# A change to a kernel

A Trainium2 kernel in Tile. Each change is traced through the code before it is run; then its result is given, and at the end why.

## The inputs

From the reference program:

~~~python
kernel_name = 'mk_conv_seq_d2_conv_nchw512_ba0c9a'
def setup_inputs(seed: int = 0):
    np.random.seed(seed)
    _w = jnp.asarray
    def _rec_inputs():
        import jax
        import jax.numpy as jnp
        _gk = jax.random.key(seed)
        x = -0.0003929 + 0.9999 * jax.random.normal(jax.random.fold_in(_gk, 1), (8, 512, 64, 64), jnp.float32)
        return x
    x = _rec_inputs()
    def _L0_conv_setup():
        import jax, jax.numpy as jnp
        import numpy as np
        B, C, H, W = (8, 512, 64, 64)
        K = 8
        def conv1x1(x, w, b):
            return jnp.einsum('bchw,oc->bohw', x, w) + b[None, :, None, None]
        def maxpool2x2(x):
            b, c, h, w = x.shape
            return x.reshape(b, c, h // 2, 2, w // 2, 2).max(axis=(3, 5))
        key = jax.random.key(seed)
        ks = jax.random.split(key, 9)
        Cqk, Cv = (C // K, C // 2)
        sc = lambda fan_in: 1.0 / np.sqrt(fan_in)
        return {'x': jax.random.normal(ks[0], (B, C, H, W), jnp.float32), 'Wf': jax.random.normal(ks[1], (Cqk, C), jnp.float32) * sc(C), 'bf': jnp.zeros((Cqk,), jnp.float32), 'Wg': jax.random.normal(ks[2], (Cqk, C), jnp.float32) * sc(C), 'bg': jnp.zeros((Cqk,), jnp.float32), 'Wh': jax.random.normal(ks[3], (Cv, C), jnp.float32) * sc(C), 'bh': jnp.zeros((Cv,), jnp.float32), 'Wv': jax.random.normal(ks[4], (C, Cv), jnp.float32) * sc(Cv), 'bv': jnp.zeros((C,), jnp.float32), 'gamma': jnp.float32(0.5)}
    _L0_conv_all = _L0_conv_setup()
    _L0_conv_in = {k: v for k, v in _L0_conv_all.items() if k in ('Wf', 'bf', 'Wg', 'bg', 'Wh', 'bh', 'Wv', 'bv', 'gamma', )}
    del _L0_conv_all
    def _L1_conv_setup():
        import jax, jax.numpy as jnp
        import numpy as np
        PARAM = 10.0
        EPS = 1e-10
        def delu(x):
            return PARAM * jax.nn.relu(x) + jnp.exp(PARAM * jnp.minimum(x, 0.0))
        key = jax.random.key(seed)
        ks = jax.random.split(key, 8)
        B, C, H, W = (8, 512, 64, 64)
        d = C // 8
        x = jax.random.normal(ks[0], (B, C, H, W), dtype=jnp.float32)
        wq = jax.random.normal(ks[1], (d, C), dtype=jnp.float32) * 0.02
        bq = jnp.zeros((d,), dtype=jnp.float32)
        wk = jax.random.normal(ks[2], (d, C), dtype=jnp.float32) * 0.02
        bk = jnp.zeros((d,), dtype=jnp.float32)
        wv = jax.random.normal(ks[3], (C, C), dtype=jnp.float32) * 0.02
        bv = jnp.zeros((C,), dtype=jnp.float32)
        gamma = jnp.zeros((1,), dtype=jnp.float32) + 0.5
        return {'x': x, 'wq': wq, 'bq': bq, 'wk': wk, 'bk': bk, 'wv': wv, 'bv': bv, 'gamma': gamma}
    _L1_conv_all = _L1_conv_setup()
    _L1_conv_in = {k: v for k, v in _L1_conv_all.items() if k in ('wq', 'bq', 'wk', 'bk', 'wv', 'bv', 'gamma', )}
    del _L1_conv_all
    return {
        "x": x,
        "L0_conv_Wf": _L0_conv_in["Wf"],
        "L0_conv_bf": _L0_conv_in["bf"],
        "L0_conv_Wg": _L0_conv_in["Wg"],
        "L0_conv_bg": _L0_conv_in["bg"],
        "L0_conv_Wh": _L0_conv_in["Wh"],
        "L0_conv_bh": _L0_conv_in["bh"],
        "L0_conv_Wv": _L0_conv_in["Wv"],
        "L0_conv_bv": _L0_conv_in["bv"],
        "L0_conv_gamma": _L0_conv_in["gamma"],
        "L1_conv_wq": _L1_conv_in["wq"],
        "L1_conv_bq": _L1_conv_in["bq"],
        "L1_conv_wk": _L1_conv_in["wk"],
        "L1_conv_bk": _L1_conv_in["bk"],
        "L1_conv_wv": _L1_conv_in["wv"],
        "L1_conv_bv": _L1_conv_in["bv"],
        "L1_conv_gamma": _L1_conv_in["gamma"],
    }
~~~

## The kernel

This version passes the check below. Parts that the changes do not touch are left out, as marked.

~~~python
from contextlib import ExitStack
import concourse.bass as bass
import concourse.tile as tile
from concourse import mybir
from concourse._compat import with_exitstack
from concourse.masks import make_identity
F32 = mybir.dt.float32
U16 = mybir.dt.uint16
AF = mybir.ActivationFunctionType
ALU = mybir.AluOpType
AX = mybir.AxisListType
PARAM = 10.0
EPS = 1e-10
P = 128
QP = 32
CH = 512
SAFE = 1e27
@with_exitstack
def tile_two_attention_blocks(
    ctx: ExitStack,
    tc: tile.TileContext,
    x: bass.AP,
# ... lines 23 to 39 left out
):
    nc = tc.nc
    B, C, H, W = x.shape
    N = H * W
    D = WfT.shape[1]
    CV = WhT.shape[1]
    KT = C // P
    VT = CV // P
    NCHUNK = N // CH
    M = N // 4
    MT = M // P
    NT = CH // P
    TOTAL = B * NCHUNK
    HN = CH // 2
# ... lines 54 to 56 left out
    const = ctx.enter_context(tc.tile_pool(name="const", bufs=1))
    w_fg = const.tile([P, KT, 2 * D], F32, name="w_fg")
    nc.scalar.dma_start(out=w_fg[:, :, 0:D], in_=WfT.rearrange("(k p) o -> p k o", p=P))
    nc.scalar.dma_start(out=w_fg[:, :, D : 2 * D], in_=WgT.rearrange("(k p) o -> p k o", p=P))
    w_h = const.tile([P, KT, CV], F32, name="w_h")
    nc.scalar.dma_start(out=w_h, in_=WhT.rearrange("(k p) o -> p k o", p=P))
    b_fg = const.tile([P, 1], F32, name="b_fg")
    nc.scalar.dma_start(out=b_fg[0:D], in_=bf.rearrange("(p o) -> p o", o=1))
    nc.scalar.dma_start(out=b_fg[D : 2 * D], in_=bg.rearrange("(p o) -> p o", o=1))
    b_h = const.tile([P, VT], F32, name="b_h")
    nc.scalar.dma_start(out=b_h, in_=bh.rearrange("(k p) -> p k", p=P))
    w_v = const.tile([P, VT, C], F32, name="w_v")
    b_v0 = const.tile([P, KT], F32, name="b_v0")
    g0 = const.tile([P, 1], F32, name="g0")
    w_kqk = const.tile([P, KT, 3 * D], F32, name="w_kqk")
    b_kq = const.tile([P, 2], F32, name="b_kq")
    b_v1 = const.tile([P, C], F32, name="b_v1")
    g1 = const.tile([P, 1], F32, name="g1")
    ident = const.tile([P, P], F32, name="ident")
    make_identity(nc, ident)
    two = const.tile([P, D], F32, name="two")
    nc.gpsimd.tensor_tensor(two, ident[:, 0:D], ident[:, D : 2 * D], ALU.add)
    ones = const.tile([P, P], F32, name="ones")
    nc.gpsimd.memset(ones, 1.0)
    kk = const.tile([P, CH], F32, name="kk")
    kb = const.tile([P, P], F32, name="kb")
    nc.gpsimd.memset(kb, 0.0)
    gb_v0 = const.tile([P, KT], F32, name="gb_v0")
    b10_kq = const.tile([P, 2], F32, name="b10_kq")
    def winograd_weights(name, a11, a12, a21, a22, shape):
        t = const.tile([P, 4] + shape, F32, name=name)
        s1, s2, s3, s4 = (t[:, i] for i in range(4))
        def form():
            nc.vector.tensor_tensor(s1, a21, a22, ALU.add)
            nc.vector.tensor_tensor(s2, s1, a11, ALU.subtract)
            nc.vector.tensor_tensor(s3, a11, a21, ALU.subtract)
            nc.vector.tensor_tensor(s4, a12, s2, ALU.subtract)
        return {1: a11, 2: a12, 3: s4, 4: a22, 5: s1, 6: s2, 7: s3}, form
# ... lines 95 to 117 left out
    def prepare_late():
        nc.vector.tensor_scalar(gb_v0, b_v0, g0, None, ALU.mult)
        nc.vector.tensor_scalar(w_v, w_v, g0, None, ALU.mult)
        form_w_v7()
        nc.vector.tensor_scalar(b10_kq, b_kq, PARAM, None, ALU.mult)
        nc.vector.tensor_scalar(b_v1, b_v1, g1, None, ALU.mult)
    chk = const.tile([P, 2, TOTAL], F32, name="chk")
    def half(e):
        return slice(e * D, (e + 1) * D)
    def run(ctx, general):
        xa = ctx.enter_context(tc.tile_pool(name="xa", bufs=1))
        xb = ctx.enter_context(tc.tile_pool(name="xb", bufs=1))
        yc = ctx.enter_context(tc.tile_pool(name="yc", bufs=2))
        image = ctx.enter_context(tc.tile_pool(name="image", bufs=2))
        fpool = ctx.enter_context(tc.tile_pool(name="fpool", bufs=9))
        qpool = ctx.enter_context(tc.tile_pool(name="qpool", bufs=5))
        work1 = ctx.enter_context(tc.tile_pool(name="work1", bufs=1))
        work = ctx.enter_context(tc.tile_pool(name="work", bufs=2))
        temp = ctx.enter_context(tc.tile_pool(name="temp", bufs=7))
        turned = ctx.enter_context(tc.tile_pool(name="turned", bufs=1))
        small = ctx.enter_context(tc.tile_pool(name="small", bufs=4))
        rows = ctx.enter_context(tc.tile_pool(name="rows", bufs=2, space=bass.MemoryType.DRAM))
        psum = ctx.enter_context(tc.tile_pool(name="psum", bufs=8, space=bass.MemoryType.PSUM))
        def bank(name):
            return psum.tile([P, CH], F32, tag="m", name=name)
        def scratch(name):
            return temp.tile([P, CH], F32, tag="t", name=name)
        def blocks(name, tag):
            return work1.tile([P, 4, HN], F32, tag=tag, name=name)
        LEAD = NCHUNK + 1
        x_a, x_b = {}, {}
        def load_a(a):
            b, j = divmod(a, NCHUNK)
            if a == LEAD - 2:
                x_a[a] = xb.tile([P, KT, CH], F32, tag="xb", name=f"xa_{a}")
            elif a < LEAD - 2 and a % 3 < 2:
                if a == 0:
                    x_a["early"] = work1.tile([P, 2, KT, CH], F32, tag="E", name="x_early")
                x_a[a] = x_a["early"][:, a % 3]
            else:
                x_a[a] = xa.tile([P, KT, CH], F32, tag="xa", name=f"xa_{a}")
            if a == 0:
                for k in range(KT):
                    nc.sync.dma_start(out=x_a[a][:, k, :], in_=xr[b, :, k, bass.ts(j, CH)])
            else:
                if a == 1:
                    nc.gpsimd.tensor_copy(x_a[a][0:1, 0, 0:1], w_fg[0:1, 0, 2 * D - 1 : 2 * D])
                nc.sync.dma_start(out=x_a[a], in_=xr[b, :, :, bass.ts(j, CH)])
        def waits(s):
            return TOTAL - NCHUNK <= s < TOTAL - 1
        def load_b(s):
            b, j = divmod(s, NCHUNK)
            if waits(s - 1) and s % 2:
                x_b[s] = xa.tile([P, KT, CH], F32, tag="xa", name=f"xb_{s}")
            else:
                x_b[s] = xb.tile([P, KT, CH], F32, tag="xb", name=f"xb_{s}")
            nc.sync.dma_start(out=x_b[s], in_=xr[b, :, :, bass.ts(j, CH)])
        st = {}
        fgs, fs, vps = {}, {}, {}
        th, hs, es, sums, totals, rq, rtots, te, os_, to = ({} for _ in range(10))
        pxs, x_last, stored, late = [], {}, {}, {}
        kTs, xTs, pks, qq, halves, turned_halves = ({} for _ in range(6))
        def pool(dst, src):
            nc.vector.tensor_reduce(
                dst.rearrange("p (a b) -> p a b", b=W // 2),
                src.rearrange("p (a r b c) -> p a b r c", r=2, b=W // 2, c=2),
                AX.XY, ALU.max,
            )
        def image_of(a):
            b, j = divmod(a, NCHUNK)
            if j == 0 and b not in st:
                st[b] = {
                    "g": image.tile([P, MT // 2, P], F32, tag="g", name=f"g_{b}"),
                    "vT": image.tile([P, MT, CV], F32, tag="vT", name=f"vT_{b}"),
                    "ks": image.tile([P, NCHUNK], F32, tag="ks", name=f"ks_{b}"),
                    "G": image.tile([P, C], F32, tag="G", name=f"G_{b}"),
                }
            return st[b]
        def a_fg(a, at, t, t_f):
            j = a % NCHUNK
            def product():
                fg = fgs[a] = bank(f"fg_{a}")
                for k in range(KT):
                    nc.tensor.matmul(
                        fg, w_fg[:, k, :], x_a[a][:, k, :], start=(k == 0), stop=(k == KT - 1)
                    )
            def out_g():
                gp = work1.tile([P, P], F32, tag="gp", name=f"gp_{a}")
                pool(gp[D : 2 * D, :], fgs[a][D : 2 * D, :])
                nc.vector.tensor_scalar(
                    image_of(a)["g"][half(j % 2), j // 2, :], gp[D : 2 * D, :], b_fg[D : 2 * D],
                    None, ALU.add,
                )
            def out_f():
                fg = fgs[a]
                f = fs[a] = fpool.tile([P, CH], F32, tag="f", name=f"f_{a}")
                for e in range(2):
                    nc.scalar.activation(f[half(e)], fg[0:D], AF.Identity, bias=b_fg[0:D])
            at(t, product)
            at(t_f, out_f)
            at(t + 3.5, out_g)
        def a_h(a, at, t_sums, t, t_out_3, t_pool):
            hk = KT // 2
            def sums_of_x():
                b11, b12, b21, b22 = (
                    x_a[a][:, bass.ts(i, hk), bass.ts(j, HN)] for i in range(2) for j in range(2)
                )
                ta, tb = blocks(f"tha_{a}", "T2"), blocks(f"thb_{a}", "T3")
                t1, t2, t3, t4 = (u[:, bass.ts(i, hk), :] for u in (ta, tb) for i in range(2))
                nc.gpsimd.tensor_tensor(t1, b12, b11, ALU.subtract)
                nc.gpsimd.tensor_tensor(t2, b22, t1, ALU.subtract)
                nc.gpsimd.tensor_tensor(t3, b22, b12, ALU.subtract)
                nc.gpsimd.tensor_tensor(t4, t2, b21, ALU.subtract)
                th[a] = {1: b11, 2: b21, 3: b22, 4: t4, 5: t1, 6: t2, 7: t3}
            m = {}
            def product(i):
                m[i] = bank(f"H{i}_{a}")[:, 0:HN]
                for k in range(hk):
                    nc.tensor.matmul(
                        m[i], w_h7[i][:, k, :], th[a][i][:, k, :], start=(k == 0), stop=(k == hk - 1)
                    )
            def copy_1():
                u = m["m1"] = scratch(f"h1_{a}")
                nc.scalar.copy(u[:, 0:HN], m[1])
            def out_1():
                h = hs[a] = blocks(f"h_{a}", "T4").rearrange("p (v j) n -> p v (j n)", v=VT)
                nc.vector.tensor_tensor(h[:, 0, 0:HN], m["m1"][:, 0:HN], m[2], ALU.add)
            def out_2():
                h, u, w = hs[a], m["m1"], scratch(f"h2_{a}")
                u2, u3 = u[:, HN:CH], w[:, 0:HN]
                nc.vector.tensor_tensor(u2, u[:, 0:HN], m[6], ALU.add)
                nc.vector.tensor_tensor(h[:, 0, HN:CH], u2, m[5], ALU.add)
                nc.vector.tensor_tensor(h[:, 0, HN:CH], h[:, 0, HN:CH], m[3], ALU.add)
                m["u2"], m["u3"] = u2, u3
            def out_3():
                h, u2, u3 = hs[a], m["u2"], m["u3"]
                nc.vector.tensor_tensor(u3, u2, m[7], ALU.add)
                nc.vector.tensor_tensor(h[:, 1, HN:CH], u3, m[5], ALU.add)
                nc.vector.tensor_tensor(h[:, 1, 0:HN], u3, m[4], ALU.subtract)
            def out_pool():
                vp = vps[a] = work1.tile([P, VT, P], F32, tag="vp", name=f"vp_{a}")
                for v in range(VT):
                    pool(vp[:, v, :], hs[a][:, v, :])
            at(t_sums, sums_of_x)
            for i, n in ((1, 0), (2, 2), (3, 3), (6, 5), (5, 6), (7, 7), (4, 8)):
                at(t + 0.86 * n, product, i)
            at(t + 2.0, copy_1)
            at(t + 4.45, out_1)
            at(t + 6.1, out_2)
            at(t_out_3, out_3)
            at(t_pool, out_pool)
        def bias_v(a):
            for v in range(VT):
                vp = vps[a][:, v, :]
                nc.scalar.activation(vp, vp, AF.Identity, bias=b_h[:, v : v + 1])
        def split_v(a):
            w = work1.tile([P, 2, CH], U16, tag="w0", name=f"wv_{a}").rearrange("p h n -> p (h n)")
            w = halves["v", a] = w[:, 0 : 2 * CV]
            w = w.rearrange("p (h v n) -> p h v n", h=2, v=VT)
            nc.scalar.copy(w, vps[a].bitcast(U16).rearrange("p v (n h) -> p h v n", h=2))
        def turn_v(a):
            u = work1.tile([P, 2 * NT, P], U16, tag="u0", name=f"uv_{a}")[:, 0 : 2 * VT, :]
            turned_halves["v", a] = u
            nc.sync.dma_start_transpose(out=u, in_=halves["v", a])
        def join_v(a):
            b, j = divmod(a, NCHUNK)
            v = st[b]["vT"][:, j, :].bitcast(U16).rearrange("p (v c h) -> p h v c", v=VT, h=2)
            nc.scalar.copy(v, turned_halves["v", a].rearrange("p (h v) c -> p h v c", h=2))
        def a_turn(a):
            b, j = divmod(a, NCHUNK)
            vT = bank(f"pvT_{a}")
            for v in range(VT):
                nc.tensor.transpose(vT[:, bass.ts(v, P)], vps[a][:, v, :], ident)
            nc.scalar.copy(st[b]["vT"][:, j, :], vT[:, 0:CV])
        def sums_of_v(b):
# ... lines 293 to 296 left out
            s1, s2, s3, s4 = (
                work1.tile([P, hm, P], F32, tag=f"S{i}", name=f"S{i}_{b}") for i in range(1, 5)
# ... lines 299 to 304 left out
        def weigh(s, i):
            g = st[s // NCHUNK]["g"]
            sc = [bank(f"s_{s}_{i}_{e}") for e in range(2)]
            for e in range(2):
                nc.tensor.matmul(sc[e], g[half(e), i, :], fs[s][half(e), :], start=True, stop=True)
            if i == 0:
                es[s] = work1.tile([P, MT, CH], F32, tag="E", name=f"E_{s}")
            for e in range(2):
                nc.scalar.activation(es[s][:, 2 * i + e, :], sc[e], AF.Exp)
        def weigh_general(s, t):
            g = st[s // NCHUNK]["g"]
            sc = [bank(f"s_{s}_{t}_{e}") for e in range(2)]
            for e in range(2):
                nc.tensor.matmul(
                    sc[e], fs[s][half(e), bass.ts(t, P)], g[half(e), :, :], start=True, stop=True
                )
            nmaxs = []
            for e in range(2):
                nmaxs.append(small.tile([P, 1], F32, tag="nmax", name=f"nmax_{s}_{t}_{e}"))
                nc.vector.tensor_reduce(nmaxs[e], sc[e], AX.X, ALU.max, negate=True)
            nc.vector.tensor_tensor(nmaxs[0], nmaxs[0], nmaxs[1], ALU.min)
            if t == 0:
                es[s] = work1.tile([P, MT, CH], F32, tag="E", name=f"E_{s}")
            for e in range(2):
                p = scratch(f"p_{s}_{t}_{e}")
                nc.scalar.activation(p, sc[e], AF.Exp, bias=nmaxs[0])
                tr = bank(f"tr_{s}_{t}_{e}").rearrange("p (i n) -> p i n", n=P)
                for i in range(MT // 2):
                    nc.tensor.transpose(tr[:, i, :], p[:, bass.ts(i, P)], ident)
                for i in range(MT // 2):
                    nc.vector.tensor_copy(es[s][:, 2 * i + e, bass.ts(t, P)], tr[:, i, :])
        def weigh_two(s, i):
            (weigh_general if general else weigh)(s, i)
            (weigh_general if general else weigh)(s, i + 1)
        def sum_of_e(s, m):
            if m == 2:
                r = sums[s] = work1.tile([P, 2, CH], F32, tag="r", name=f"r_{s}")
                nc.vector.tensor_tensor(r, es[s][:, 0:2, :], es[s][:, 2:4, :], ALU.add)
            elif m < MT:
                nc.vector.tensor_tensor(sums[s], sums[s], es[s][:, m : m + 2, :], ALU.add)
            else:
                r = sums[s]
                nc.vector.tensor_tensor(r[:, 0, :], r[:, 0, :], r[:, 1, :], ALU.add)
        def by_quarters(s):
            return 1 < s < TOTAL - NCHUNK
        def total(s):
            if not by_quarters(s):
                totals[s] = bank(f"tot_{s}")
                nc.tensor.matmul(totals[s], ones, sums[s][:, 0, :], start=True, stop=True)
                return
            pt = totals[s] = bank(f"tot_{s}")[:, 0:P]
            for i in range(NT):
                nc.tensor.matmul(
                    pt[bass.ts(i, QP), :], ones[:, 0:QP], sums[s][:, 0, bass.ts(i, P)],
                    start=True, stop=True,
                )
        def invert(s):
            if by_quarters(s):
                rq[s] = work1.tile([P, P], F32, tag="rq", name=f"rq_{s}")
            else:
                rq[s] = rtots[s] = bank(f"rtot_{s}") if s else scratch(f"rtot_{s}")
            nc.vector.reciprocal(rq[s], totals[s])
        def spread_inverses(s):
            d = rows.tile([NT, P], F32, tag="rd", name=f"rd_{s}")
            nc.sync.dma_start(out=d, in_=rq[s][0:P:QP, :])
            u = rtots[s] = scratch(f"rb_{s}")
            nc.sync.dma_start(out=u, in_=d.rearrange("(o i) n -> o (i n)", o=1).to_broadcast([P, CH]))
        def keep_inverses(s):
            u, rtots[s] = rtots[s], bank(f"rtot_{s}")
            nc.scalar.copy(rtots[s], u)
        def look(s):
            pt = totals[s]
            nc.scalar.activation(pt, pt, AF.Copy, accum_out=chk[:, 0, s : s + 1])
            nc.scalar.activation(pt, rq[s], AF.Copy, accum_out=chk[:, 1, s : s + 1])
        def block(s, i, j):
            return es[s][:, bass.ts(i, MT // 2), bass.ts(j, HN)]
        def normalize_block(s, i, j):
            b = block(s, i, j)
            r = rtots[s][:, bass.ts(j, HN)].unsqueeze(1).to_broadcast([P, MT // 2, HN])
            nc.vector.tensor_tensor(b, b, r, ALU.mult)
        def sums_of_e(s, i):
            if i == 1:
                te[s] = {1: block(s, 0, 0), 2: block(s, 1, 0), 3: block(s, 1, 1)}
                te[s][5] = blocks(f"T1_{s}", "T1")
                nc.vector.tensor_tensor(te[s][5], block(s, 0, 1), block(s, 0, 0), ALU.subtract)
            elif i == 2:
                te[s][6] = blocks(f"T2_{s}", "T2")
                nc.vector.tensor_tensor(te[s][6], block(s, 1, 1), te[s][5], ALU.subtract)
            elif i == 3:
                te[s][7] = blocks(f"T3_{s}", "T3")
                nc.vector.tensor_tensor(te[s][7], block(s, 1, 1), block(s, 0, 1), ALU.subtract)
            else:
                te[s][4] = blocks(f"T4_{s}", "T4")
                nc.vector.tensor_tensor(te[s][4], te[s][6], block(s, 1, 0), ALU.subtract)
        def attend(s, at, ts):
            v7, hm, m = st[s // NCHUNK]["v7"], MT // 2, {}
            def product(i):
                m[i] = bank(f"M{i}_{s}")[:, 0:HN]
                for k in range(hm):
                    nc.tensor.matmul(
                        m[i], v7[i][:, k, :], te[s][i][:, k, :], start=(k == 0), stop=(k == hm - 1)
                    )
                if i == 1:
                    m["m1"] = scratch(f"m1_{s}")
                    nc.scalar.copy(m["m1"][:, 0:HN], m[1])
            def out_2():
                o = os_[s] = work1.tile([P, VT, CH], F32, tag="o", name=f"o_{s}")
                nc.vector.tensor_tensor(o[:, 0, 0:HN], m["m1"][:, 0:HN], m[2], ALU.add)
            def out_6():
                m["u3"] = scratch(f"u3_{s}")
                m["u2"] = m["m1"][:, HN:CH]
                nc.vector.tensor_tensor(m["u2"], m["m1"][:, 0:HN], m[6], ALU.add)
            def out_5():
                o = os_[s]
                nc.vector.tensor_tensor(o[:, 0, HN:CH], m["u2"], m[5], ALU.add)
                nc.vector.tensor_tensor(o[:, 0, HN:CH], o[:, 0, HN:CH], m[3], ALU.add)
                to[s] = blocks(f"to_{s}", "T1")
                nc.vector.tensor_tensor(to[s][:, 0], o[:, 0, HN:CH], o[:, 0, 0:HN], ALU.subtract)
            def out_7():
                o, u3 = os_[s], m["u3"][:, 0:HN]
                nc.vector.tensor_tensor(u3, m["u2"], m[7], ALU.add)
                nc.vector.tensor_tensor(o[:, 1, HN:CH], u3, m[5], ALU.add)
            def out_4():
                o, u3 = os_[s], m["u3"][:, 0:HN]
                nc.vector.tensor_tensor(o[:, 1, 0:HN], u3, m[4], ALU.subtract)
                nc.vector.tensor_tensor(to[s][:, 1], o[:, 1, HN:CH], to[s][:, 0], ALU.subtract)
                nc.vector.tensor_tensor(to[s][:, 2], o[:, 1, HN:CH], o[:, 0, HN:CH], ALU.subtract)
                nc.vector.tensor_tensor(to[s][:, 3], to[s][:, 1], o[:, 1, 0:HN], ALU.subtract)
            outs = {2: out_2, 6: out_6, 5: out_5, 7: out_7, 4: out_4}
            for i, (t, t_out) in ts.items():
                at(t, product, i)
                if i in outs:
                    at(t_out, outs[i])
        def project(s, at, t, t_store):
            m = {}
            def of_x(i, j):
                return x_b[s][:, 2 * i : 2 * i + 2, bass.ts(j, HN)]
            def product(i):
                o, u = os_[s], to[s]
                b = {
                    1: o[:, 0, 0:HN], 2: o[:, 1, 0:HN], 3: o[:, 1, HN:CH],
                    4: u[:, 3], 5: u[:, 0], 6: u[:, 1], 7: u[:, 2],
                }[i]
                more = i in (6, 5, 3)
                if not more:
                    m[i] = bank(f"N{i}_{s}").rearrange("p (k n) -> p k n", k=2)
                a = m[1] if more else m[i]
                for k in range(2):
                    nc.tensor.matmul(
                        a[:, k, :], w_v7[i][:, bass.ts(k, P)], b, start=not more and k == 0,
                        stop=True, skip_group_check=more or k > 0,
                    )
            def evict(ij):
                u = scratch(f"n{ij[0]}{ij[1]}_{s}").rearrange("p (k n) -> p k n", k=2)
                for k in range(2):
                    c = 2 * ij[0] + k
                    nc.scalar.activation(
                        u[:, k, :], m[1][:, k, :], AF.Identity, bias=gb_v0[:, c : c + 1]
                    )
                nc.gpsimd.tensor_tensor(of_x(*ij), of_x(*ij), u, ALU.add)
            def add(ij, i, op):
                nc.vector.tensor_tensor(of_x(*ij), of_x(*ij), m[i], op)
            def add_rest():
                for k in range(2):
                    x = x_b[s][:, k, HN:CH]
                    nc.vector.scalar_tensor_tensor(
                        x, m[1][:, k, :], gb_v0[:, k : k + 1], x, ALU.add, ALU.add
                    )
            def store():
                b, j = divmod(s, NCHUNK)
                nc.sync.dma_start(out=outr[b, :, :, bass.ts(j, CH)], in_=x_b[s])
# ... lines 476 to 487 left out
        def features(s):
            e = s % 2
            pk = bank(f"pk_{s}")
            for i in range(KT):
                nc.tensor.matmul(
                    pk, w_kqk[:, i, e * D : (e + 2) * D], x_b[s][:, i, :],
                    start=(i == 0), stop=(i == KT - 1),
                )
            pks[s] = pk
        def features_exp(s):
            e, pk = s % 2, pks[s]
            ex, r = pks[s] = scratch(f"e_{s}"), scratch(f"r_{s}")
            nc.scalar.activation(ex, pk, AF.Exp, bias=b10_kq[:, e : e + 1], scale=PARAM)
            nc.scalar.activation(r, pk, AF.Relu, bias=b10_kq[:, e : e + 1], scale=PARAM)
        def features_sum(s):
            b, j = divmod(s, NCHUNK)
            ex, r = pks[s]
            if j % 2 == 0:
                qq[s // 2] = qpool.tile([P, CH], F32, tag="qq", name=f"qq_{s // 2}")
            nc.vector.scalar_tensor_tensor(
                kk, ex, 1.0, r, ALU.min, ALU.add, accum_out=st[b]["ks"][:, j : j + 1]
            )
        def copy_q(s):
            q = half(1 - s % 2)
            nc.scalar.copy(qq[s // 2][q, :], kk[q, :])
        def split_k(s):
            k = half(s % 2)
            w = halves["k", s] = work1.tile([P, 2, CH], U16, tag="w2", name=f"wk_{s}")
            nc.scalar.copy(w[k], kk[k].bitcast(U16).rearrange("p (n h) -> p h n", h=2))
        def turn_k_halves(s):
            u = work1.tile([P, 2 * NT, P], U16, tag="u2", name=f"uk_{s}")
            u = u.rearrange("p i c -> p (i c)")[:, 0 : 2 * NT * D]
            u = turned_halves["k", s] = u.rearrange("p (i c) -> p i c", c=D)
            w = halves["k", s][half(s % 2)]
            nc.sync.dma_start_transpose(out=u, in_=w.rearrange("p h n -> p (h n)"))
        def join_k(s):
            kT = kTs[s] = work.tile([P, NT, D], F32, tag="kT", name=f"kT_{s}")
            nc.gpsimd.tensor_copy(
                kT.bitcast(U16).rearrange("p t (c h) -> p h t c", h=2),
                turned_halves["k", s].rearrange("p (h t) c -> p h t c", h=2),
            )
        def split_x(s, k):
            w = halves[s, k] = work1.tile([P, 2, CH], U16, tag=f"w{k}", name=f"w_{s}_{k}")
            nc.scalar.copy(w, x_b[s][:, k, :].bitcast(U16).rearrange("p (n h) -> p h n", h=2))
        def turn_halves(s, k):
            u = turned_halves[s, k] = work1.tile(
                [P, 2 * NT, P], U16, tag=f"u{k}", name=f"u_{s}_{k}"
            )
            nc.sync.dma_start_transpose(out=u, in_=halves[s, k].rearrange("p h n -> p (h n)"))
        def join_x(s, k):
            if s not in xTs:
                xTs[s] = turned.tile([P, NT, C], F32, tag="xT", name=f"xT_{s}")
            v = xTs[s].bitcast(U16).rearrange("p t (k c h) -> p k h t c", k=KT, h=2)
            u = turned_halves[s, k].rearrange("p (h t) c -> p h t c", h=2)
            nc.scalar.copy(v[:, k], u)
        def turn_x(s):
            pxs[:] = [bank(f"px_{s}_{t}") for t in range(NT)]
            for t in range(NT):
                for k in range(KT):
                    nc.tensor.transpose(pxs[t][:, bass.ts(k, P)], x_b[s][:, k, bass.ts(t, P)], ident)
        def copy_x(s):
            xTs[s] = turned.tile([P, NT, C], F32, tag="xT", name=f"xT_{s}")
            for t in range(NT):
                if t < NT // 2:
                    nc.vector.tensor_copy(xTs[s][:, t, :], pxs[t])
                else:
                    nc.scalar.copy(xTs[s][:, t, :], pxs[t])
        def turn_k(s):
            pt = bank(f"pkT_{s}").rearrange("p (t n) -> p t n", n=P)
            for t in range(NT):
                nc.tensor.transpose(pt[:, t, :], kk[:, bass.ts(t, P)], ident)
            kTs[s] = work.tile([P, NT, D], F32, tag="kT", name=f"kT_{s}")
            nc.scalar.copy(kTs[s], pt[:, :, half(s % 2)])
# ... lines 561 to 563 left out
            def product():
                pg = m["pg"] = bank(f"pg_{s}")
                for t in range(NT):
                    nc.tensor.matmul(
                        pg[half(t % 2), :], kTs[s][:, t, :], xTs[s][:, t, :],
                        start=(t < 2), stop=(t >= NT - 2),
                    )
            def out():
                if j == 0:
                    nc.vector.tensor_copy(G, m["pg"])
                else:
                    nc.vector.tensor_tensor(G, G, m["pg"], ALU.add)
            at(t, product)
            at(t_out, out)
        def load_wv1(b):
            if b < B - 1:
                w = yc.tile([P, KT, C], F32, tag="y", name=f"w_v1_{b}")
            else:
                w = image.tile([P, KT, C], F32, tag="vT", name=f"w_v1_{b}")
            st[b]["w_v1"] = w
            nc.sync.dma_start(out=w, in_=wv1r)
        def start_kb(b):
            s = st[b]
            kp = small.tile([P, 1], F32, tag="kp", name=f"kp_{b}")
# ... lines 588 to 590 left out
            kx = small.tile([P, 1], F32, tag="kx", name=f"kx_{b}")
            nc.vector.tensor_copy(kx[0:D], kp[D : 2 * D])
            nc.vector.tensor_copy(kx[D : 2 * D], kp[0:D])
            ksum = s["ksum"] = image.tile([P, 1], F32, tag="ksum", name=f"ksum_{b}")
# ... lines 595 to 599 left out
        def turn_G(b, at, t):
            s = st[b]
            def product():
                pt = bank(f"pGT_{b}").rearrange("p (k d) -> p k d", d=P)[:, :, 0:D]
                for k in range(KT):
                    nc.tensor.matmul(
                        pt[:, k, :], s["G"][:, bass.ts(k, P)], two, start=True, stop=True
                    )
                gT = s["gT"] = work1.tile([P, KT, D], F32, tag="gT", name=f"gT_{b}")
                nc.scalar.mul(gT, pt, g1)
            at(t, product)
        def make_KV(b, at, t, t_out):
            s = st[b]
            hc = C // 2
            def product():
                pkv = s["pkv"] = bank(f"pkv_{b}")
                for k in range(KT):
                    for h in range(2):
                        nc.tensor.matmul(
                            pkv[half(h), 0:hc], s["gT"][:, k, :], s["w_v1"][:, k, bass.ts(h, hc)],
                            start=(k == 0), stop=(k == KT - 1),
                        )
            def out():
                kv = s["kv"] = work1.tile([P, C], F32, tag="kv", name=f"kv_{b}")
                for h in range(2):
                    c = bass.ts(h, hc)
                    nc.vector.scalar_tensor_tensor(
                        kv[half(h), c], b_v1[half(h), c], s["ksum"][half(h)], s["pkv"][half(h), 0:hc],
                        ALU.mult, ALU.add,
                    )
                nc.gpsimd.tensor_copy(kv[half(1), 0:hc], kv[half(0), 0:hc])
                nc.vector.tensor_copy(kv[half(0), hc:C], kv[half(1), hc:C])
            at(t, product)
            at(t_out, out)
        def normalize(pair, at, t, t_invert, t_out):
            m = {}
            def product():
                pd = m["pd"] = bank(f"pd_{pair}")[:, 0:P]
                for i in range(NT):
                    nc.tensor.matmul(
                        pd[bass.ts(i, QP), :], kb[:, D - QP // 2 : D + QP // 2],
                        qq[pair][:, bass.ts(i, P)], start=True, stop=True,
                    )
            def inversion():
                rd = work1.tile([P, P], F32, tag="rq", name=f"rq_pd_{pair}")
                nc.vector.reciprocal(rd, m["pd"])
                d = rows.tile([2 * NT, P], F32, tag="rn", name=f"rn_{pair}_row")
                nc.sync.dma_start(out=d, in_=rd[0 : P : QP // 2, :])
                rn = m["rn"] = scratch(f"rn_{pair}")
                for e in range(2):
                    row = d.rearrange("(i e) n -> e i n", e=2)[e : e + 1]
                    nc.sync.dma_start(
                        out=rn[half(e)].rearrange("p (i n) -> p i n", n=P),
                        in_=row.to_broadcast([D, NT, P]),
                    )
            def out():
                nc.vector.tensor_tensor(qq[pair], qq[pair], m["rn"], ALU.mult)
# ... lines 657 to 659 left out
        def finish(pair, ks, at, t, t_out):
            b, jp = divmod(pair, NCHUNK // 2)
            m = {}
            def product():
                kv = st[b]["kv"]
                y = m["y"] = yc.tile([P, 2, 2, CH], F32, tag="y", name=f"y_{pair}_{ks[0]}")
                for i, k in enumerate(ks):
                    for e in range(2):
                        pa = bank(f"pa_{pair}_{k}_{e}")
                        hf = half(1 - e)
                        nc.tensor.matmul(
                            pa, kv[hf, bass.ts(k, P)], qq[pair][hf, :], start=True, stop=True
                        )
                        nc.scalar.copy(y[:, i, e, :], pa)
            def out():
                nc.gpsimd.dma_start(
                    out=outr[b, :, ks[0] : ks[0] + 2, bass.ts(jp, 2 * CH)],
                    in_=m["y"].rearrange("p k e n -> p k (e n)"), accum_op=ALU.add,
                )
            at(t, product)
            if t_out is None:
                late["out"] = out
            else:
                at(t_out, out)
        def place(s, *tiles):
            b, j = divmod(s, NCHUNK)
            x_last[s] = []
            for t in tiles:
                k, n = len(x_last[s]), t.shape[1]
                nc.sync.dma_start(out=t, in_=outr[b, :, k : k + n, bass.ts(j, CH)])
                stored.setdefault(s, []).append((t, k, n))
                x_last[s] += [t[:, i, :] for i in range(n)]
        def place_first(s):
            place(s, *(fpool.tile([P, 1, CH], F32, tag="f", name=f"x1_{s}_{k}") for k in range(KT)))
        def place_small(s, tag):
            place(s, *(
                work1.tile([P, 1, CH], F32, tag=f"{tag}{k}", name=f"x1_{s}_{k}") for k in range(KT)
            ))
        def place_half(s, *tags):
            place(s, *(work1.tile([P, 2, CH], F32, tag=t, name=f"x1_{s}_{t}") for t in tags))
        def place_two(s):
            e = work1.tile([P, MT, CH], F32, tag="E", name=f"x1_{s}")
            place(s, e[:, 0:KT, :])
            place(s + 1, e[:, KT:MT, :])
        def divisors(pair):
            if "d" not in late:
                late["d"] = bank("d").rearrange("p (i t e) -> p i t e", t=NT, e=2)[:, 0 : NCHUNK // 2]
            for t in range(NT):
                nc.tensor.matmul(
                    late["d"][:, pair % (NCHUNK // 2), t, :], qq[pair][:, bass.ts(t, P)],
                    kb[:, 0:P:D], start=True, stop=True,
                )
        def invert_divisors(n):
            if n == 0:
                late["rd"] = small.tile([P, NCHUNK // 2, NT, 2], F32, tag="rd", name="rd")
            i = slice(2 * n, 2 * n + 2)
            nc.vector.reciprocal(late["rd"][:, i], late["d"][:, i])
        def spread(pair):
            u = scratch(f"u_{pair}")
            r = late["rd"][:, pair % (NCHUNK // 2)].rearrange("p t e -> p (t e)")
            nc.scalar.copy(
                u.rearrange("p (i d) -> p i d", d=D), r.unsqueeze(2).to_broadcast([P, 2 * NT, D])
            )
            sp = late[pair] = bank(f"sp_{pair}")
            for t in range(NT):
                nc.tensor.transpose(sp[:, bass.ts(t, P)], u[:, bass.ts(t, P)], ident)
        def scale(pair):
            nc.vector.tensor_tensor(qq[pair], qq[pair], late[pair], ALU.mult)
# ... lines 728 to 742 left out
        def store_last(pair, h):
            for s in (2 * pair, 2 * pair + 1):
                b, j = divmod(s, NCHUNK)
                for t, k, n in stored[s]:
                    if n == KT:
                        t, k, n = t[:, bass.ts(h, KT // 2), :], h * KT // 2, KT // 2
                    if k // (KT // 2) == h:
                        nc.sync.dma_start(out=outr[b, :, k : k + n, bass.ts(j, CH)], in_=t)
        def step(s):
            here, after = 0 <= s < TOTAL, 0 <= s + 1 < TOTAL
            a = s + LEAD
            b, j = divmod(s, NCHUNK)
            b_c = b - 1
# ... lines 756 to 758 left out
            def at(t, fn, *args):
                work.append((t, len(work), fn, args))
            if here and s <= TOTAL - NCHUNK:
                at(0.5, load_b, s)
            if TOTAL - NCHUNK <= s < TOTAL - 1:
                at(24.9, load_b, s + 1)
            if 0 <= a and a + 2 < LEAD:
                at(0.0, load_a, a + 2)
            if LEAD <= a + 1 < TOTAL:
                at(38.5, load_a, a + 1)
            if c_here and here and j == 0:
                at(0.6, load_wv1, b_c)
            if here:
                attend(s, at, {
                    1: (0.0, None), 2: (1.7, 3.5), 3: (3.9, None), 6: (14.4, 16.1), 5: (16.2, 20.5),
                    7: (17.9, 21.8), 4: (19.6, 22.5),
                })
                at(-0.6, sums_of_e, s, 3)
                at(0.3, sums_of_e, s, 4)
            if 0 <= s - 1 < TOTAL:
                late_k = waits(s - 1)
                if late_k:
# ... lines 781 to 783 left out
                    at(26.25, copy_q, s - 1)
                elif here:
                    at(0.1, copy_q, s - 1)
                else:
                    at(-0.5, features_exp, s - 1)
                    at(-0.4, features_sum, s - 1)
                    at(-0.39, copy_q, s - 1)
                if late_k:
                    for i, k in enumerate((2, 3, 0, 1)):
                        at(13.2 + 0.1 * i, join_x, s - 1, k)
                elif here:
                    at(-0.45, join_x, s - 1, 3)
                    at(1.8, join_x, s - 1, 0)
                    at(2.3, join_x, s - 1, 1)
                if here:
                    if late_k:
                        at(29.3, turn_k, s - 1)
                    else:
                        at(3.6, join_k, s - 1)
                if here:
                    gather(s - 1, at, *((30.9, 32.6) if late_k else (12.6, 13.5)))
            if c_here and here and j == 0:
                at(0.2, start_kb, b_c)
                turn_G(b_c, at, 21.2 if a < TOTAL else 19.5)
                if a >= TOTAL:
                    make_KV(b_c, at, 21.4, 24.2)
            if s == TOTAL - NCHUNK:
                at(8.0, late["out"])
            if c_here and here and j == 1 and a <= TOTAL:
                make_KV(b_c, at, 5.5, 5.55)
            if c_here and here and j == 0:
                normalize(pair, at, 12.65, 13.7, 38.6)
            if c_here and here and j % 2 == 1 and j < NCHUNK - 1:
                normalize(pair + 1, at, 12.65, 13.7, 38.6)
            if c_here and here and j % 2 == 1:
                cover = a == TOTAL
                finish(pair, (0, 1), at, 21.4 if cover else 9.2, 24.9 if cover else 22.6)
                finish(pair, (2, 3), at, 32.4 if cover else 10.9, None if cover else 22.7)
            if 0 <= a < TOTAL:
                a_h(a, at, 19.7, 29.1, 38.2 if here else 36.9, 38.4 if here else 37.8)
                a_fg(a, at, 21.3, 28.35 if here and j == 0 else 26.0)
            if 0 <= a - 1 < TOTAL:
                at(18.5, bias_v, a - 1)
                early = a == NCHUNK
                if early:
                    at(24.9, a_turn, a - 1)
                else:
                    at(18.6, split_v, a - 1)
                    at(18.7, turn_v, a - 1)
                    at(32.0, join_v, a - 1)
                if a % NCHUNK == 0:
                    at(25.0 if early else 39.0, sums_of_v, (a - 1) // NCHUNK)
            if s == -2:
                at(31.2, weigh_two, 0, 0)
                at(31.3, weigh_two, 0, 2)
                for m, t in ((2, 33.6), (4, 33.7), (6, 35.3), (8, 35.4)):
                    at(t, sum_of_e, 0, m)
            if after:
                n = s + 1
                if here:
                    at(5.7, weigh_two, n, 0)
                    at(7.5, weigh_two, n, 2)
                    for m, t in ((2, 9.3), (4, 10.6), (6, 11.8), (8, 13.1)):
                        at(t, sum_of_e, n, m)
                if not here:
                    t, t_invert = 24.85, 24.86
                elif s == 0 or a == TOTAL:
                    t, t_invert = 21.2, 22.6
                elif a > TOTAL and s % 2 == 0:
                    t, t_invert = 19.55, 19.6
                else:
                    t, t_invert = 16.1 if j % 2 == 1 and c_here else 17.85, 18.0
                at(t, total, n)
                at(t_invert, invert, n)
                if by_quarters(n):
                    at(18.01, spread_inverses, n)
                    at(23.0, keep_inverses, n)
                if not general:
                    at(28.4 if t_invert > 22 else 21.5, look, n)
                at(24.3 if here else 24.87, normalize_block, n, 0, 1)
                at(26.0, normalize_block, n, 0, 0)
                at(27.3, normalize_block, n, 1, 1)
                at(29.2, normalize_block, n, 1, 0)
                at(33.6, sums_of_e, n, 1)
                at(36.0, sums_of_e, n, 2)
            if here:
                project(s, at, 24.8, 37.6)
                if not waits(s):
                    at(35.0, features, s)
                    if s < TOTAL - 1:
                        at(37.2, features_exp, s)
                        at(37.3, features_sum, s)
                        at(37.4, split_k, s)
                        at(37.5, turn_k_halves, s)
                if s < TOTAL - 1:
                    for i, k in enumerate((2, 3, 0, 1)):
                        at(33.8 + i, split_x, s, k)
                        at(33.9 + i, turn_halves, s, k)
                    if not waits(s):
                        at(37.35, join_x, s, 2)
                else:
                    at(40.4, turn_x, s)
            if not general and s == -LEAD:
                at(0.1, load_late)
            if not general and s == -5:
                at(0.0, prepare_late)
            first = TOTAL - NCHUNK
            if s == TOTAL - 4:
                at(30.0, load_wv1, B - 1)
            if s == TOTAL - 2:
                at(37.3, place_first, first)
            if s == TOTAL - 1:
                at(0.7, place_small, first + 1, "w")
                at(5.0, place_small, first + 2, "u")
                at(22.0, place_half, first + 3, "T2", "T3")
                at(22.1, place_two, first + 5)
                at(36.9, place_half, first + 4, "T1", "T4")
            if s == TOTAL:
                pairs = [first // 2 + i for i in range(NCHUNK // 2)]
                x_last[s - 1] = [x_b[s - 1][:, k, :] for k in range(KT)]
# ... lines 904 to 927 left out
                        at(8.5 + 4 * i + 2 * h, store_last, p, h)
            for _, _, fn, args in sorted(work, key=lambda w: w[:2]):
                fn(*args)
        load_a(0)
        load_a(1)
        for s in range(-LEAD, TOTAL + 1):
            step(s)
    ENGINES = {
# ... lines 936 to 938 left out
    with ExitStack() as stack, tc.manual_schedule(engines=ENGINES):
        run(stack, general=False)
    least = const.tile([P, 1], F32, name="least")
    good = const.tile([P, 2 * TOTAL], F32, name="good")
    nc.vector.tensor_scalar(good, chk.rearrange("p c s -> p (c s)"), SAFE, None, ALU.is_lt)
    nc.vector.tensor_reduce(least, good, AX.X, ALU.min)
    with tc.tile_pool(name="row", bufs=1, space=bass.MemoryType.PSUM) as last:
        row = last.tile([1, P], F32, name="row")
        nc.tensor.transpose(row, least, ident)
        nc.vector.tensor_reduce(least[0:1], row, AX.X, ALU.min)
    bad = const.tile([1, 1], mybir.dt.int32, name="bad")
    nc.vector.tensor_scalar(bad, least[0:1], 0.5, None, ALU.is_lt)
    again = nc.values_load(bad, min_val=0, max_val=1, skip_runtime_bounds_check_because="0 or 1")
    with tc.If(again > 0):
        with ExitStack() as stack, tc.manual_schedule(engines=ENGINES):
            run(stack, general=True)
_TURNED = ["L0_conv_Wf", "L0_conv_Wg", "L0_conv_Wh", "L0_conv_Wv", "L1_conv_wq", "L1_conv_wk", "L1_conv_wv"]
_INS = [
# ... lines 957 to 960 left out
_OUT = ((8, 512, 64, 64), "float32")
def kernel(**inputs):
# ... lines 963 to 967 left out
    for name in _INS:
# ... lines 969 to 975 left out
        args.append(
            nc.dram_tensor(f"in_{name}_dram", a.shape, mybir.dt.from_np(a.dtype), kind="ExternalInput").ap()
        )
    dt = mybir.dt.from_np(_np.dtype(_OUT[1]))
    args.append(nc.dram_tensor("out_0_dram", _OUT[0], dt, kind="ExternalOutput").ap())
# ... lines 981 to 985 left out
~~~

## The check

Each version is built for the chip and then run in the instruction-level simulator with its race detector on. The run must end, and the outputs must be finite and agree with the reference within bounds. A version can fail by a data race, a semaphore race, a deadlock, NaN or inf, wrong values, a read of memory that it has not written, or a refusal by the build. The simulator fills memory that was never written with NaN and refuses most reads of bytes that still belong to an earlier tile. Tile gives a tile its slot at its first write; tiles of one tag take their slots in the order in which the code first writes them, while other ready work may be reordered; a deadlock over slots is found when the kernel is built.

## Change 1, to the kernel above

~~~diff
--- before.py
+++ after.py
@@ -193,7 +193,7 @@
                     "G": image.tile([P, C], F32, tag="G", name=f"G_{b}"),
                 }
             return st[b]
-        def a_fg(a, at, t, t_f):
+        def a_fg(a, at, t, t_f, t_g):
             j = a % NCHUNK
             def product():
                 fg = fgs[a] = bank(f"fg_{a}")
@@ -215,7 +215,7 @@
                     nc.scalar.activation(f[half(e)], fg[0:D], AF.Identity, bias=b_fg[0:D])
             at(t, product)
             at(t_f, out_f)
-            at(t + 3.5, out_g)
+            at(t_g, out_g)
         def a_h(a, at, t_sums, t, t_out_3, t_pool):
             hk = KT // 2
             def sums_of_x():
@@ -265,7 +265,10 @@
             at(t + 4.45, out_1)
             at(t + 6.1, out_2)
             at(t_out_3, out_3)
-            at(t_pool, out_pool)
+            if t_pool is None:
+                late["pool", a] = out_pool
+            else:
+                at(t_pool, out_pool)
         def bias_v(a):
             for v in range(VT):
                 vp = vps[a][:, v, :]
@@ -346,7 +349,7 @@
                 r = sums[s]
                 nc.vector.tensor_tensor(r[:, 0, :], r[:, 0, :], r[:, 1, :], ALU.add)
         def by_quarters(s):
-            return 1 < s < TOTAL - NCHUNK
+            return s < TOTAL - NCHUNK
         def total(s):
             if not by_quarters(s):
                 totals[s] = bank(f"tot_{s}")
@@ -362,13 +365,20 @@
             if by_quarters(s):
                 rq[s] = work1.tile([P, P], F32, tag="rq", name=f"rq_{s}")
             else:
-                rq[s] = rtots[s] = bank(f"rtot_{s}") if s else scratch(f"rtot_{s}")
+                rq[s] = rtots[s] = bank(f"rtot_{s}")
             nc.vector.reciprocal(rq[s], totals[s])
         def spread_inverses(s):
             d = rows.tile([NT, P], F32, tag="rd", name=f"rd_{s}")
             nc.sync.dma_start(out=d, in_=rq[s][0:P:QP, :])
             u = rtots[s] = scratch(f"rb_{s}")
             nc.sync.dma_start(out=u, in_=d.rearrange("(o i) n -> o (i n)", o=1).to_broadcast([P, CH]))
+        def spread_now(s):
+            rtots[s] = bank(f"rtot_{s}")
+            for i in range(NT):
+                row = ident[:, i * QP : i * QP + 1].to_broadcast([P, P])
+                nc.tensor.matmul(
+                    rtots[s][:, bass.ts(i, P)], row, rq[s], start=True, stop=True
+                )
         def keep_inverses(s):
             u, rtots[s] = rtots[s], bank(f"rtot_{s}")
             nc.scalar.copy(rtots[s], u)
@@ -769,10 +779,14 @@
             if c_here and here and j == 0:
                 at(0.6, load_wv1, b_c)
             if here:
-                attend(s, at, {
+                ts = {
                     1: (0.0, None), 2: (1.7, 3.5), 3: (3.9, None), 6: (14.4, 16.1), 5: (16.2, 20.5),
                     7: (17.9, 21.8), 4: (19.6, 22.5),
-                })
+                }
+                if s == 0:
+                    ts.update({5: (4.0, 4.6), 6: (4.1, 4.5), 7: (4.2, 4.7), 4: (4.3, 4.8)})
+                    at(3.6, late["pool", LEAD - 1])
+                attend(s, at, ts)
                 at(-0.6, sums_of_e, s, 3)
                 at(0.3, sums_of_e, s, 4)
             if 0 <= s - 1 < TOTAL:
@@ -820,19 +834,23 @@
                 finish(pair, (0, 1), at, 21.4 if cover else 9.2, 24.9 if cover else 22.6)
                 finish(pair, (2, 3), at, 32.4 if cover else 10.9, None if cover else 22.7)
             if 0 <= a < TOTAL:
-                a_h(a, at, 19.7, 29.1, 38.2 if here else 36.9, 38.4 if here else 37.8)
-                a_fg(a, at, 21.3, 28.35 if here and j == 0 else 26.0)
+                a_h(
+                    a, at, 19.7, 29.1, 38.2 if here else 36.9,
+                    None if s in (-2, -1) else 38.4 if here else 37.8,
+                )
+                a_fg(a, at, 21.3, 28.35 if here and j == 0 else 26.0, 29.0 if s == -1 else 24.8)
             if 0 <= a - 1 < TOTAL:
-                at(18.5, bias_v, a - 1)
                 early = a == NCHUNK
+                at(25.0 if early else 18.5, bias_v, a - 1)
                 if early:
-                    at(24.9, a_turn, a - 1)
+                    at(24.87, late["pool", a - 1])
+                    at(29.2, a_turn, a - 1)
                 else:
                     at(18.6, split_v, a - 1)
                     at(18.7, turn_v, a - 1)
                     at(32.0, join_v, a - 1)
                 if a % NCHUNK == 0:
-                    at(25.0 if early else 39.0, sums_of_v, (a - 1) // NCHUNK)
+                    at(29.25 if early else 39.0, sums_of_v, (a - 1) // NCHUNK)
             if s == -2:
                 at(31.2, weigh_two, 0, 0)
                 at(31.3, weigh_two, 0, 2)
@@ -847,7 +865,9 @@
                         at(t, sum_of_e, n, m)
                 if not here:
                     t, t_invert = 24.85, 24.86
-                elif s == 0 or a == TOTAL:
+                elif s == 0:
+                    t, t_invert = 25.7, 25.75
+                elif a == TOTAL:
                     t, t_invert = 21.2, 22.6
                 elif a > TOTAL and s % 2 == 0:
                     t, t_invert = 19.55, 19.6
@@ -855,15 +875,16 @@
                     t, t_invert = 16.1 if j % 2 == 1 and c_here else 17.85, 18.0
                 at(t, total, n)
                 at(t_invert, invert, n)
-                if by_quarters(n):
+                if n < 2:
+                    at(27.4 if n else 29.15, spread_now, n)
+                elif by_quarters(n):
                     at(18.01, spread_inverses, n)
                     at(23.0, keep_inverses, n)
                 if not general:
                     at(28.4 if t_invert > 22 else 21.5, look, n)
-                at(24.3 if here else 24.87, normalize_block, n, 0, 1)
-                at(26.0, normalize_block, n, 0, 0)
-                at(27.3, normalize_block, n, 1, 1)
-                at(29.2, normalize_block, n, 1, 0)
+                ts = {0: (29.2, 29.3, 33.5, 33.52), 1: (27.45, 27.5, 28.7, 29.2)}
+                for i, t in zip((1, 0, 3, 2), ts.get(n, (24.3, 26.0, 27.3, 29.2))):
+                    at(t, normalize_block, n, i // 2, i % 2)
                 at(33.6, sums_of_e, n, 1)
                 at(36.0, sums_of_e, n, 2)
             if here:
@@ -928,6 +949,10 @@
                         at(8.5 + 4 * i + 2 * h, store_last, p, h)
             for _, _, fn, args in sorted(work, key=lambda w: w[:2]):
                 fn(*args)
+        if not general:
+            busy = bank("busy")[:, 0:P]
+            for _ in range(36):
+                nc.tensor.matmul(busy, ones, ones, start=True, stop=True)
         load_a(0)
         load_a(1)
         for s in range(-LEAD, TOTAL + 1):
~~~

### Trace

1. Hunks in diff order.
- `a_fg` takes `t_g`, the time of `out_g` (tag gp, one fg PSUM bank).
- `a_h` stores `out_pool` as `late["pool", a]` when `t_pool is None` (reads `hs[a]`, tag T4; writes tag vp).
- `by_quarters` becomes true for s = 0 and 1; `invert` then writes tag rq for them and loses its scratch branch.
- `spread_now` is new: four matmuls from `ident` and `rq[s]` into one bank.
- `attend` times for s = 0 change for products 5, 6, 7, 4; `late["pool", LEAD - 1]` goes at 3.6.
- `t_pool` is None for s = -2 and -1; `out_g` is at 29.0 for s = -1 and at 24.8 elsewhere.
- `bias_v`, `a_turn` and `sums_of_v` move at a = NCHUNK, with the held pool at 24.87.
- `total` and `invert` at s = 0 move to 25.7 and 25.75.
- `spread_now` is placed for n < 2, and the normalize times come from a table.
- 36 matmuls go into a bank named busy.

2. Numbers. N = 4096, so NCHUNK = 8, TOTAL = 64, LEAD = 9, MT = 8, HN = 256. Step s = -2 has a = 7, s = -1 has a = 8, s = 0 has a = 9. `step` sorts its entries by time and calls them, so the times fix program order only.

3. Are the keys of `late` present? Key 7 is set in step -2 and read in step -1, where `early` holds because a = 8. Key 8 is set in step -1 and read in step 0 (LEAD - 1 = 8). `late["pool", 7]` is looked up while step -1 gathers its entries, after step -2 has run. No KeyError follows, in the general run either.

4. Does the pool of a = 7 still find its tile? `h_7`, tag T4 with bufs=1, is first written at 33.55 of step -2 and finished at 36.9. The next T4 tile, `h_8`, is first written at 29.1 + 4.45 = 33.55 of step -1, and pool 7 stands at 24.87. It is in time. `bias_v(7)` at 25.0, `a_turn(7)` at 29.2 and `sums_of_v(0)` at 29.25 follow its `vps[7]`. `vp_6` was last read by `split_v` at 18.6, so vp is free at 24.87.

5. `spread_now` arithmetic. `total` puts chunk i's sums on partitions 32i..32i+31, and `rq` is [128, 128]. The stationary operand is column 32i of `ident` repeated 128 times, so every output row is `rq[32i, :]`, written at columns 128i..128i+127. That is the layout `normalize_block` wants. Four start=True writes on disjoint columns of a bank clear bits but not data, as the Trainium skill's PSUM page states, and none of them accumulates afterwards. Both operands are in SBUF and the output is one bank of 512 fp32. Legal.

6. Order of the first two inversions. n = 0: total 24.85, invert 24.86, spread 29.15, normalizes 29.2, 29.3, 33.5, 33.52, then `sums_of_e` at 33.6. n = 1: 25.7, 25.75, 27.4, then 27.45 to 29.2. `look` comes at 28.4 in both cases and reads `totals` and `rq`, both written. The zip order 1, 0, 3, 2 yields blocks (0,1), (0,0), (1,1), (1,0), each once. For later n the defaults are the former times. `invert(2)` at 18.0 of step 1 is the next rq writer, after every reader of `rq_1`.

7. The busy bank: `ones` is memset by GpSimd earlier, the output is [128, 128] and nobody reads it. Its slot can be released after the last matmul.

8. Attention of s = 0. The order is product 1 at 0.0, 2 at 1.7, 3 at 3.9, 5 at 4.0, 6 at 4.1, 7 at 4.2, 4 at 4.3; outs are 2 at 3.5, 6 at 4.5, 5 at 4.6, 7 at 4.7, 4 at 4.8. `out_6` makes u2 and u3 before `out_5` and `out_7` use them. At most M3, M5, M6, M7, M4 are live from this group, below eight banks. `to_0` (T1) is written after product 5 has read `T1_0`. The values hold.

9. Who owns T4 between steps -1 and 0? `h_8` is `blocks(f"h_{a}", "T4")`, written from 33.55 through `out_3` at 36.9 of step -1. Its reader, `out_pool` for 8, used to be at 37.8 of step -1 and is now at 3.6 of step 0. In step 0 stands `at(0.3, sums_of_e, s, 4)`. This runs `te[s][4] = blocks(f"T4_{s}", "T4")` and `nc.vector.tensor_tensor(te[s][4], te[s][6], block(s, 1, 0), ALU.subtract)`. That is the first write of `T4_0`, and it is emitted before 3.6. `work1` has bufs=1, so `T4_0` needs the only slot, which `h_8` holds until the pool has read it.

10. Can something let the pool go first? Both instructions are on the vector queue: `pool` is `nc.vector.tensor_reduce`. Under `tc.manual_schedule(engines=ENGINES)` a listed engine keeps code order, and the write at 0.3 then waits for a release that hangs on an instruction behind it in the same queue. If Vector were not listed, the pool would be ready work and could be moved up. The lines defining ENGINES (936 to 938) are left out. The vector times are placed finely among the other engines' times, which suggests that Vector is held to order.

11. Is the cycle perhaps broken by the step's other entries? `sums_of_e(0, 3)` at -0.6 takes T3, last held by `th[8]`, whose readers are H products up to 35.98 of step -1, so it closes. Nothing between 0.3 and 3.6 frees T4. Product 4 at 4.3 also needs `T4_0`. No alternate slot or early read of `h_8` exists.

12. Remaining moves. `out_g(8)` at 29.0 frees the fg bank before H1 at 29.1, and `bias_v(8)` at 18.5 of step 0 follows the pool at 3.6. The banks of step -1 after 29.1 are `rtot_0` and at most a few H banks, under eight. ENGINES, `sums_of_v` and `project` are partly or wholly unseen and are not needed for the T4 finding, apart from the reservation in step 10.

13. Weighing. The arithmetic of the new spreading and of the early attention holds up. The moved pool leaves `h_8` alive across the first write of `T4_0` in a one-slot tag, with the releasing read later on the same engine. The forecast is a deadlock over the T4 slot, found at build; the doubt is whether the unseen engine list leaves Vector free to reorder.

Verdict before the run: it deadlocks (chance of passing: 13 in 100).

### Result

The version deadlocked.

~~~text
DeadlockException: Deadlock detected!
Tile tha_9_897 (needed by I-899, InstTensorTensor from kernel.py::227) is waiting for a slot of tag 'T2' of pool 'work1' (bufs=1); all of that tag's slots are held by T2_0_794.
Tile T4_0_810 (needed by I-811, InstTensorTensor from kernel.py::408) is waiting for a slot of tag 'T4' of pool 'work1' (bufs=1); all of that tag's slots are held by h_8_777.
If the tiles on a line above must be live at the same time, raise bufs= for their tag or give some of them another tag.
  line 1006, in kernel: with tile.TileContext(nc) as tc:
~~~

## Trying a fix

Steps 9 and 10 hold: `h_8_777` keeps the one T4 slot that `T4_0_810` needs, since its pool stands at 3.6, behind the write at 0.3. The T2 line follows: `tha_9_897` waits for `T2_0_794`, which the stuck subtraction still has to read. The pool must precede 0.3.

~~~diff
--- before.py
+++ after.py
@@ -786,5 +786,5 @@
                 if s == 0:
                     ts.update({5: (4.0, 4.6), 6: (4.1, 4.5), 7: (4.2, 4.7), 4: (4.3, 4.8)})
-                    at(3.6, late["pool", LEAD - 1])
+                    at(0.2, late["pool", LEAD - 1])
                 attend(s, at, ts)
                 at(-0.6, sums_of_e, s, 3)
~~~

At 0.2 the pool has `h_8` complete from `out_3` at 36.9 of step -1, and `vp_7` was last read by `a_turn` at 29.2. T4 is then free at 0.3, product 4 gets its operand at 4.3, and T2 is free before 19.7. Counted in code order, the early products keep at most five M banks live. The remaining risk is a fault in the new spreading, or in the left-out parts, that the deadlock hid. Chance of passing: 87 in 100.

The patched version passed the check.

The run confirms that pool 8 at 0.2 of step 0 lets the build finish and the outputs agree; the patched version was not run on a chip. The patch cures the fault for the check. It gives up the place behind `out_2` at 3.5: the pool now stands ahead of the subtraction at 0.3 on Vector. Restoring 37.8 of step -1 for this one pool would be another place; that was not run.

## Why change 1 failed

The deciding rule is in the check's text: a slot is taken at a tile's first write, and tiles of one tag are first written in code order. With one slot, the last reader of the old tile must therefore not stand behind the next tile's first write on an engine held to code order. Before the change, pool 8 stood at 37.8 of step -1, ahead of every write to `T4_0`.

On a chip. The build stops while the instructions are being ordered, so no program exists and nothing reaches a chip.

The trace in hindsight. The decisive step is 9: it finds `h_8` holding T4 with its reader at 3.6, while `T4_0` is first written at 0.3.

Step 10 left open whether Vector is held to order, since the `ENGINES` lines are left out. The failing and the patched version differ only in the pool's place in the code, and only the one with the pool behind the write deadlocks, so the pool was not moved ahead of it.

Step 12 counts the banks of step -1 after 29.1 incompletely: `a_turn(7)` at 29.2 takes one more, `pvT_7`. Counted in code order, the printed entries still stay under eight.

The trace did not foresee the T2 line, which is a consequence of the T4 block. The patched version keeps `spread_now`, the busy bank and the early products, so the closings of steps 5, 7 and 8 stand in that run.

To carry over. When a change postpones the last reader of a tile in a one-slot tag, find the next tile of that tag and see whether its first write now comes before the reader in code order. If it does, the build deadlocks when the reader cannot run until that write has run, as when both are on one engine held to code order, or when the reader depends on the write through other instructions. With n slots this must hold for each of the n tiles that hold them at that write.
